# A change to a kernel

A Trainium2 kernel in raw Bass. Each change is traced through the code before it is run; then its result is given, and at the end why.

## The inputs

From the reference program:

~~~python
kernel_name = 'mk_early_fusion_d2_tok_img512_r4_1bf166'
~~~

The reference program's inputs, by name, type and shape:

~~~text
x: float32 [32, 3, 96, 96]
txt: float32 [32, 77, 128]
L0_tok_W_main: float32 [64, 768]
L0_tok_b_main: float32 [64]
L0_tok_W_sx: float32 [16, 768]
L0_tok_b_sx: float32 [16]
L0_tok_W_sy: float32 [16, 768]
L0_tok_b_sy: float32 [16]
L0_tok_ln_g: float32 [128]
L0_tok_ln_b: float32 [128]
L0_attn_qkv1_w: float32 [128, 384]
L0_attn_qkv2_w: float32 [128, 384]
L0_attn_proj_w: float32 [128, 128]
L0_attn_conv1_w: float32 [16, 6]
L0_attn_conv1_b: float32 [16]
L0_attn_conv2_w: float32 [4, 16]
L0_attn_conv2_b: float32 [4]
L0_attn_chain_logit: float32 []
L0_ffn_Wg: float32 [128, 8]
L0_ffn_W1: float32 [8, 128, 256]
L0_ffn_b1: float32 [8, 256]
L0_ffn_W2: float32 [8, 256, 128]
L0_ffn_b2: float32 [8, 128]
L1_attn_Wq: float32 [128, 128]
L1_attn_bq: float32 [128]
L1_attn_Wk: float32 [128, 128]
L1_attn_bk: float32 [128]
L1_attn_Wv: float32 [128, 128]
L1_attn_bv: float32 [128]
L1_attn_Wo: float32 [128, 128]
L1_attn_bo: float32 [128]
L1_attn_rel_k: float32 [137, 16]
L1_attn_rel_v: float32 [137, 16]
L1_ffn_router_w: float32 [128, 8]
L1_ffn_router_b: float32 [8]
L1_ffn_Wi: float32 [8, 128, 512]
L1_ffn_Wh: float32 [8, 128, 512]
L1_ffn_b: float32 [8, 512]
L1_ffn_Wo: float32 [8, 128, 128]
L1_ffn_bo: float32 [8, 128]
~~~

## The kernel

This version passes the check below. Parts that the changes do not touch are left out, as marked.

~~~python
from contextlib import ExitStack, contextmanager
import numpy as np
import concourse.bass as bass
from concourse import mybir
F32 = mybir.dt.float32
F16 = mybir.dt.float16
ALU = mybir.AluOpType
ACT = mybir.ActivationFunctionType
AX_X = mybir.AxisListType.X
B = 32
NT = 36
TX = 77
# ... lines 13 to 20 left out
    def __init__(self, engine, sem, loop=0, per=0):
        self.engine, self.sem, self.base, self.per, self.n = engine, sem, loop * per, per, 0
# ... lines 23 to 49 left out
def after(engine, sem, count):
    if count > 0:
        engine.wait_ge(sem, count)
# ... lines 53 to 69 left out
def norm_and_turn(nc, name, h, hT, ps, ident, eps, hn=None, gate=None, gate_in=None, gate_count=0):
# ... lines 71 to 318 left out
def logic_attention(nc, h, hT, ps, ident, eps, dram, room):
# ... lines 320 to 328 left out
    with Phase(nc, "la") as ph:
# ... lines 330 to 349 left out
        S, ST = sb("S", [N, 4, 2, W]), sb("ST", [N, 2, W])
# ... lines 351 to 359 left out
        names = ("zeroed act_setup dve_setup qk_made qk_ready S_made half_made S_out ST_out top_ready shifted "
                 "conv_made hid_ready gate_made opened_ready PT_made PT1_out PT2_out V_made V_ready prod_made tail_made ln_ready tail_logged "
                 "T_ready chain_made ych_step ych_ready ET_made ET_ready base_made y_step yT_ready out_made added "
# ... lines 363 to 372 left out
        def ok(b):
            return 0 <= b < B
# ... lines 375 to 378 left out
        def banks(bank, parts=N):
# ... lines 380 to 393 left out
        with ph.block() as block:
            @block.sync
            def _(sp):
# ... lines 397 to 423 left out
                for p in range(-3, B):
# ... lines 425 to 439 left out
                    if ok(z):
                        sp.wait_ge(s["ST_out"], 2 * z + 2)
# ... lines 442 to 470 left out
                    if ok(f):
                        pool.wait_ge(s["inv_ready"], f + 1)
                        for i in range(2):
                            x = P[:, f % 2, i, :, 0:N]
                            pool.tensor_tensor(x, x, per_head(inv[:, i * H:(i + 1) * H]), ALU.mult).then_inc(s["P_ready"], 1)
                    if ok(z) and p < 0:
                        shift(z, 0)
                    if ok(z):
                        shift(z, 1)
                    if ok(m):
                        pool.wait_ge(s["E_inv"], m + 1)
                        x = by_head(mix[:, m % 2])
                        pool.tensor_tensor(x, x, per_head(mix_inv[:]), ALU.mult).then_inc(s["E_ready"], 1)
            @block.tensor
            def _(pe):
                def conv(c, g):
                    slot = (G * c + g) % RING
                    if g == G:
                        pe.wait_ge(left_in[c % 2], 16 * (c // 2 + 1))
                    else:
                        pe.wait_ge(ring[slot], 16 * ((G * c + g) // RING + 1))
                    for i in range(4 if g < G else 1):
                        u = 2 * g + i // 2
                        if i == 0 and g == 0:
                            after(pe, s["hid_ready"], UNITS * c)
                            pe.wait_ge(s["ln_ready"], 2 * min(c + 2, B))
                        elif i % 2 == 0 and g:
                            pe.wait_ge(s["hid_ready"], UNITS * c + u - 1)
                        rows = slice(32 * i, 32 * i + 32)
                        for hf in range(2):
                            x = slice(hf * HALF, (hf + 1) * HALF)
                            mm = pe.matmul(ps[64 * hf:64 * hf + 64, CA + i, 0:HALF], w1[rows].rearrange("p r o -> p (r o)"),
                                           left[:, c % 2, x] if g == G else pairs[rows, slot, x], start=True, stop=True)
                        if i % 2 or g == G:
                            mm.then_inc(s["conv_made"], 1)
                def gates(c, g):
                    if g % 2 == 0:
                        after(pe, s["opened_ready"], PAIRS * c + g // 2)
                    if g == 0:
                        after(pe, s["ET_ready"], c - 2)
                        after(pe, s["qk_ready"], min(c + 4, B))
                    if g == 1:
                        after(pe, s["ych_ready"], min(c + 2, B))
                    pe.wait_ge(s["hid_ready"], UNITS * c + (2 * g + 2 if g < G else UNITS))
                    for i in range(4 if g < G else 1):
                        mm = pe.matmul(ps[32 * i:32 * i + 32, GA + g % 2, 0:HALF], w2[:].rearrange("p r c k -> p (r c k)"),
                                       hid[:, (2 * g + i // 2) % 4, i % 2, :], start=True, stop=True)
                    mm.then_inc(s["gate_made"], 1)
                def score(z, i, part):
                    if part == 0:
                        if i == 0:
                            pe.wait_ge(s["qk_ready"], z + 1)
                            after(pe, s["tail_logged"], z - 1)
                            after(pe, s["S_out"], 2 * z)
                            after(pe, s["added"], z - 5)
                            after(pe, s["ST_out"], 2 * z)
                        elif z < 3:
                            if i == 3:
                                after(pe, s["ych_ready"], z - 1)
                        elif i < 3:
                            pe.wait_ge(s["ST_out"], 2 * z + i)
                        else:
                            pe.wait_ge(s["S_out"], 2 * z + 1)
                    else:
                        pe.wait_ge(s["half_made"], 4 * z + i + 1)
                    for t in range(2):
                        for bank in range(2):
                            j = 2 * part + bank
                            rows = slice(32 * j, 32 * j + 32)
                            sides = k[rows, col(t)], q[rows, i % 2, col(t)]
                            mm = pe.matmul(ps[0:N, bank_of(z, i) + bank, col(2 * t + part)], *(sides if i < 2 else sides[::-1]),
                                           start=True, stop=True)
                    mm.then_inc(s["S_made"] if part else s["half_made"], 1)
                def turn_softmax(f, i):
                    pe.wait_ge(s["P_ready"], 2 * f + i + 1)
                    after(pe, s["ln_ready"], 2 * f)
                    if f < 2:
                        pe.wait_ge(s["ST_out"] if i == 0 else s["S_out"], 2 * f + (4 if i == 0 else 3))
                    for hd in range(H):
                        tr = pe.transpose(ps[0:N, (CB, CA)[i] + hd // HB, col(hd % HB)], P[:, f % 2, i, hd, 0:N], ident[0:N, 0:N])
                    tr.then_inc(s["PT_made"], 1)
                def values(f):
                    pe.wait_ge(s["S_out"], 2 * min(f + 2, B))
                    pe.matmul(ps[0:N, X, 0:2 * D], hT[:, f, :], w_v[:], start=True, stop=True).then_inc(s["V_made"], 1)
                def right_product(f):
                    pe.wait_ge(s["PT1_out"], f + 1)
                    for hd in range(H):
                        mm = pe.matmul(ps[0:N, CB + hd // HB, col(hd % HB)], PT[:, 0, col(hd)], P[:, f % 2, 1, hd, 0:N],
                                       start=True, stop=True)
                    mm.then_inc(s["prod_made"], 1)
                def left_product(f):
                    pe.wait_ge(s["PT2_out"], f + 1)
                    pe.wait_ge(s["V_ready"], f + 1)
                    for hd in range(H):
                        bank, at = (CA + hd // 3, hd % 3) if hd < FIRST else (X, hd - FIRST)
                        mm = pe.matmul(ps[0:N, bank, at * PV:(at + 1) * PV], PT[:, 1, col(hd)], P[:, f % 2, 0, hd, :],
                                       start=True, stop=True)
                        if hd == FIRST - 1:
                            mm.then_inc(s["prod_made"], 1)
                    mm.then_inc(s["tail_made"], 1)
# ... lines 571 to 577 stand in the diff
                    tr.then_inc(s["ET_made"], 1)
                def attend(bank, values_of, weights):
                    for t in range(2):
                        for j in range(4):
                            mm = pe.matmul(ps[32 * j:32 * j + 32, bank, col(t)], values_of[:, 32 * j:32 * j + 32],
                                           weights[:, col(2 * j + t)], start=True, stop=True)
                    return mm
                def chain(b):
                    pe.wait_ge(s["tail_logged"], b + 1)
                    after(pe, s["opened_ready"], PAIRS * (b - 1))
                    after(pe, s["ET_ready"], b - 3)
                    attend(GA + 1, T[:], PT[:, 0]).then_inc(s["chain_made"], 1)
                def base(e):
                    pe.wait_ge(s["ET_ready"], e + 1)
                    after(pe, s["added"], e)
                    after(pe, s["S_out"], 2 * min(e + 6, B))
                    attend(Y, V1[:, e % 5], ET[:]).then_inc(s["base_made"], 1)
# ... lines 595 to 601 stand in the diff
                            mm = pe.matmul(ps[:, GA, col(2 * side + t)], w[:, t, :], hT[:, b, :], start=True, stop=True)
                    mm.then_inc(s["qk_made"], 1)
                def output(e):
                    pe.wait_ge(s["yT_ready"], e + 1)
                    pe.matmul(ps[0:N, Y, 256:256 + D], yT[:], w_out[:], start=True, stop=True).then_inc(s["out_made"], 1)
                def turn_rows(k):
                    pe.wait_ge(s["rows_ready"], TURNS.index(k) + 1)
                    if k == 0:
                        pe.wait_ge(s["hid_ready"], UNITS * B)
                    elif k == 4:
                        pe.wait_ge(s["ET_ready"], B)
                    elif k == 6:
                        pe.wait_ge(s["ych_ready"], B)
                    elif k == 7:
                        pe.wait_ge(s["added"], B)
                    for i in range(4):
                        tr = pe.transpose(ps[:, k, i * N:(i + 1) * N], rows[:, 4 * k + i, :], ident[0:N, 0:N])
                    tr.then_inc(s["rows_turned"], 1)
                def gate_rows(k):
                    pe.wait_ge(s["rows_moved"], TURNS.index(k) + 1)
                    for i in range(4):
                        mm = pe.matmul(ps[0:N, k, 4 * N + 8 * i:4 * N + 8 * i + 8], hT[:, 4 * k + i, :], w_gate[:], start=True, stop=True)
                    mm.then_inc(s["gated"], 1)
                pe.wait_ge(consts_in, ALL_IN)
                pe.wait_ge(s["dve_setup"], 6)
                for p in PERIODS:
                    e, f = p - 2, p + 2
                    for g in range(STEPS):
                        if g == 0 and ok(p + 1):
                            chain(p + 1)
                        if ok(p):
                            conv(p, g)
                        if ok(p) and g:
                            gates(p, g - 1)
# ... lines 636 to 647 stand in the diff
                    if p == B:
                        for four in range(4):
                            turn_rows(four)
                            if four >= 2:
                                gate_rows(four - 2)
                        gate_rows(2)
                        gate_rows(3)
                    if p == B + 1:
                        turn_rows(6)
                    if ok(f):
# ... lines 658 to 665 stand in the diff
                turn_rows(5)
                gate_rows(6)
                gate_rows(4)
                turn_rows(7)
                gate_rows(5)
                gate_rows(7)
                pe.wait_ge(s["gated"], 8)
            @block.scalar
            def _(act):
                def units(c, u):
                    act.wait_ge(s["conv_made"], UNITS * c + u + 1)
                    if u >= 4:
                        act.wait_ge(s["gate_made"], STEPS * c + (u - 4) // 2 + 1)
                    else:
                        after(act, s["gate_made"], STEPS * c - (1 if u < 2 else 0))
                    bank, n = (CA, CB)[u % 2], 2 if u < 2 * G else 1
                    act.activation(hid[:, u % 4, 0:n], ps[:, bank:bank + n, 0:HALF], ACT.Gelu_apprx_tanh, bias=b1[:])\
                       .then_inc(s["hid_ready"], 1)
                def open_gates(c, pair):
                    act.wait_ge(s["gate_made"], STEPS * c + 2 * pair + 2)
                    after(act, gates_in[pair % 2], 64 * ((PAIRS * c + pair) // 2))
                    act.activation(opened[:, pair % 2], ps[:, GA:GA + 2, 0:HALF], ACT.Tanh, bias=b2[:], scale=0.5)\
                       .then_inc(s["opened_ready"], 1)
                def turned_scores(z, i):
                    act.wait_ge(s["S_made"], 4 * z + i + 1)
                    if i == 0 and z >= 1:
                        act.wait_ge(S_saved[(z - 1) % 2], 64 * ((z - 1) // 2 + 1))
                    act.activation(as_scored(ST[:, i]), scored(z, i), ACT.Copy).then_inc(s["ST_out"], 1)
                def raise_mix(m):
                    act.wait_ge(s["mixed"], m + 1)
                    act.activation(mix[:, m % 2], mix[:, m % 2], ACT.Exp, scale=0.5).then_inc(s["E_raised"], 1)
                def raise_scores(z):
                    act.wait_ge(s["shifted"], 2 * z + 2)
                    x = P[:, z % 2].rearrange("p i h n -> p (i h) n")[:, :, 0:N]
                    act.activation(x, x, ACT.Exp).then_inc(s["P_raised"], 1)
                def raise_difference(c):
                    act.wait_ge(s["abs_ready"], c + 1)
                    act.activation(soft[:], soft[:], ACT.Exp, scale=-1.0).then_inc(s["abs_raised"], 1)
                def softplus(c):
                    act.wait_ge(s["abs_raised"], c + 1)
                    act.activation(soft[:], soft[:], ACT.Ln, bias=one[0:N]).then_inc(s["soft_logged"], 1)
                def log_right(f):
                    act.wait_ge(s["prod_made"], 2 * f + 1)
                    act.activation(two(Cr[:, f % 3]), banks(CB), ACT.Ln, bias=tiny[0:N]).then_inc(s["ln_ready"], 1)
                def log_left(f):
                    act.wait_ge(s["T_ready"], 2 * f + 1)
                    if f >= 1:
                        act.wait_ge(ln_saved[(f - 1) % 2], 64 * ((f - 1) // 2 + 1))
                    x = ps[0:N, CA:CA + 2, 0:3 * PV].rearrange("p k (h n) -> p k h n", n=PV)
                    act.activation(Cl[:, 0:FIRST * N].rearrange("p (k h n) -> p k h n", k=2, n=N), x[:, :, :, 0:N],
                                   ACT.Ln, bias=tiny[0:N]).then_inc(s["ln_ready"], 1)
                    act.wait_ge(s["T_ready"], 2 * f + 2)
                    x = ps[0:N, X, 0:2 * PV].rearrange("p (h n) -> p h n", n=PV)
                    act.activation(Cl[:, FIRST * N:W].rearrange("p (h n) -> p h n", n=N), x[:, :, 0:N],
                                   ACT.Ln, bias=tiny[0:N]).then_inc(s["tail_logged"], 1)
                def root(n, images):
                    act.wait_ge(s["row_var"], n + 1)
                    act.activation(ln["std"][:, images], ln["var"][:, images], ACT.Sqrt, bias=eps[0:N], scale=1.0 / D)\
                       .then_inc(s["row_std"], 1)
                def scale_rows(k):
                    act.wait_ge(s["row_scale"], 1)
                    if k == 0:
                        act.wait_ge(s["tail_made"], B)
                    for b in range(4 * k, 4 * k + 4):
                        a = act.activation(rows[:, b, :], h[:, b, :], ACT.Identity, bias=ln["offset"][:, b:b + 1],
                                           scale=ln["rstd"][:, b:b + 1])
                    a.then_inc(s["rows_ready"], 1)
                def move_rows(k):
                    act.wait_ge(s["rows_turned"], TURNS.index(k) + 1)
                    act.activation(hT[:, 4 * k:4 * k + 4, :], ps[:, k, 0:4 * N].rearrange("p (b n) -> p b n", n=N),
                                   ACT.Copy).then_inc(s["rows_moved"], 1)
                act.wait_ge(consts_in, ALL_IN)
                signal(act, act.activation(w_chain[:], w_chain[:], ACT.Tanh, scale=0.5), s["act_setup"], 1)
                act.wait_ge(s["dve_setup"], 6)
                for p in PERIODS:
                    m, f, z = p - 1, p + 2, p + 3
                    for u in range(UNITS):
                        if ok(p):
                            units(p, u)
                            if u in (5, 9, 13):
# ... lines 746 to 784 left out
            def _(dve):
# ... lines 786 to 858 left out
                def values(f):
                    dve.wait_ge(s["V_made"], f + 1)
                    dve.tensor_copy(V1[:, f % 5], ps[0:N, X, 0:D])
                    after(dve, s["tail_made"], f - 1)
                    dve.tensor_copy(P[:, f % 2, 0, :, N:PV], ps[0:N, X, D:2 * D].rearrange("p (h d) -> p h d", d=DK)).then_inc(s["V_ready"], 1)
# ... lines 864 to 868 left out
                def turned_mix(e):
                    dve.wait_ge(s["ET_made"], e + 1)
                    after(dve, s["base_made"], e)
                    dve.tensor_copy(two(ET[:]), banks(GA)).then_inc(s["ET_ready"], 1)
                def transported(f):
                    dve.wait_ge(s["prod_made"], 2 * f + 2)
                    after(dve, s["chain_made"], f)
                    dve.tensor_scalar(T[:, 0:FIRST * DK].rearrange("p (k h d) -> p k h d", k=2, d=DK),
                                      ps[0:N, CA:CA + 2, 0:3 * PV].rearrange("p k (h n) -> p k h n", n=PV)[:, :, :, N:PV],
                                      w_chain[:], None, ALU.mult).then_inc(s["T_ready"], 1)
                    dve.wait_ge(s["tail_made"], f + 1)
                    dve.tensor_scalar(T[:, FIRST * DK:D].rearrange("p (h d) -> p h d", d=DK),
                                      ps[0:N, X, 0:2 * PV].rearrange("p (h n) -> p h n", n=PV)[:, :, N:PV],
                                      w_chain[:], None, ALU.mult).then_inc(s["T_ready"], 1)
                def attended(e):
                    dve.wait_ge(s["base_made"], e + 1)
                    after(dve, s["out_made"], e)
                    dve.wait_ge(s["ych_ready"], e + 1)
                    signal(dve, dve.scalar_tensor_tensor(yT[:], ps[:, Y, col(0)], half_mask[:, 0:1], ych[:, e % 4], ALU.mult, ALU.add),
                           s["y_step"], e + 1)
                    dve.scalar_tensor_tensor(yT[:], ps[:, Y, col(1)], half_mask[:, 1:2], yT[:], ALU.mult, ALU.add).then_inc(s["yT_ready"], 1)
                def projected(b):
                    dve.wait_ge(s["qk_made"], b + 1)
                    after(dve, s["S_made"], 4 * b)
                    for i in range(2):
                        dve.tensor_scalar(q[:, i], ps[:, GA, 0:2 * N], which[:, i:i + 1], None, ALU.mult)
                    dve.tensor_copy(k[:], ps[:, GA, 2 * N:4 * N]).then_inc(s["qk_ready"], 1)
                def add_output(e):
                    dve.wait_ge(s["out_made"], e + 1)
                    dve.tensor_tensor(h[:, e, :], ps[0:N, Y, 256:256 + D], h[:, e, :], ALU.add).then_inc(s["added"], 1)
                steps = Steps(dve, s["ln_step"])
                def row_statistics(lo, hi):
                    dve.wait_ge(s["added"], hi)
                    for b in range(lo, hi):
                        dve.bn_stats(ln["stats"][:, b, :], h[:, b, :]).then_inc(s["row_stats"], 1)
                def row_variance(images):
                    dve.wait_ge(s["row_stats"], images.stop)
                    ln_variance(dve, steps, ln, images, s["row_var"])
                def row_scale(n, images):
                    dve.wait_ge(s["row_std"], n + 1)
                    ln_scale(dve, steps, ln, images, s["row_scale"])
                def setup(i, instruction):
                    signal(dve, instruction, s["dve_setup"], i)
                setup(1, dve.memset(one[:], 1.0))
                setup(2, dve.memset(tiny[:], 1e-6))
                dve.wait_ge(consts_in, ALL_IN)
                setup(3, dve.tensor_tensor(w1[:], key_hot[:].unsqueeze(2).broadcast_to([128, 4, 16]),
                                           w1_rows[:].unsqueeze(1).broadcast_to([128, 4, 16]), ALU.mult))
                setup(4, dve.tensor_tensor(w2[:], g_hot[:].rearrange("p (r k) -> p r k", k=2).unsqueeze(2).broadcast_to([128, 4, 4, 2]),
                                           w2_rows[:].unsqueeze(1).unsqueeze(3).broadcast_to([128, 4, 4, 2]), ALU.mult))
                setup(5, dve.tensor_scalar(b2[:], b2[:], 0.5, None, ALU.mult))
                dve.wait_ge(s["act_setup"], 1)
                setup(6, dve.tensor_scalar(w_chain[:], w_chain[:], 0.5, 0.5, ALU.mult, ALU.add))
                for p in PERIODS:
                    m, c, e, f, z = p - 1, p, p - 2, p + 2, p + 3
                    if ok(p + 1):
                        chained(p + 1)
                    if p == B:
                        row_scale(0, slice(0, EARLY))
                    if ok(m):
                        softplus(m)
                        for i in range(1, 6):
                            mixing(m, i)
                    if ok(m):
                        mix_sum(m)
                    if ok(f) and p < 0:
                        sums(f)
                    if ok(z):
                        straight_scores(z, 0)
                    if ok(m):
                        mix_shift(m)
                    if ok(z):
                        top_of(z, 0)
                    if ok(f) and p >= 0:
                        sums(f)
                    if ok(z):
                        straight_scores(z, 1)
                        top_of(z, 1)
                    if ok(c):
                        absolute(c)
                    if p == B - 1:
                        row_statistics(0, EARLY)
                        row_variance(slice(0, EARLY))
# ... lines 952 to 959 stand in the diff
                        turned_mix(e)
                    if ok(f):
# ... lines 962 to 969 stand in the diff
                row_variance(slice(EARLY, B))
                row_scale(1, slice(EARLY, B))
                dve.wait_ge(s["row_scale"], 2)
                for b in range(EARLY, B):
                    x = dve.tensor_scalar(rows[:, b, :], h[:, b, :], ln["rstd"][:, b:b + 1], ln["offset"][:, b:b + 1], ALU.mult, ALU.add)
                x.then_inc(s["rows_ready"], 1)
def expert_choice(nc, h, hT, ps, ident, dram, room):
    E, F, TOP, PLACES = 8, 256, 2 * N // 8, 32
    HALF, Q = B // 2, 4
    GROUPS = HALF // Q
    with Phase(nc, "ec") as ph:
        sb = ph.sb
        hn = room[:, 0:B * D].rearrange("p (b d) -> p b d", b=B)
        w1, b1 = sb("w1", [D, E, F]), sb("b1", [128, E, 2])
        w2, b2 = sb("w2", [128, E, 2, D]), sb("b2", [128, E, D])
        place_no = sb("place_no", [N, PLACES])
        consts_in = ph.sem("consts_in")
        with ph.block() as block:
            @block.sync
            def _(sp):
                sp.dma_start(place_no[:], dram["ec_place_no"].partition_broadcast(N)).then_inc(consts_in, 16)
                sp.dma_start(b1[:], dram["ec_b1"]).then_inc(consts_in, 16)
                sp.dma_start(w1[:], dram["ec_w1"]).then_inc(consts_in, 16)
                sp.dma_start(w2[:], dram["ec_w2"]).then_inc(consts_in, 16)
                sp.dma_start(b2[:].rearrange("p e d -> p (e d)"), dram["ec_b2"].partition_broadcast(128)).then_inc(consts_in, 16)
        gate, place = sb("gate", [N, B, E]), sb("place", [N, B, E])
        peak, total, inv = sb("peak", [N, B]), sb("total", [N, B]), sb("inv", [N, B])
        rows = sb("rows", [128, 2, N])
        left, best = sb("left", [128, 2, N]), sb("best", [128, 2, 4, 8])
        above, equal, rank = sb("above", [128, 2, N]), sb("equal", [128, 2, N]), sb("rank", [128, 2, N])
        room, ones = sb("room", [128, 2]), sb("ones", [128, N])
        hot, weighted = sb("hot", [N, 2, E, Q, PLACES]), sb("weighted", [N, 2, E, Q, PLACES])
        chosen_x = sb("chosen_x", [D, 2, E, HALF, PLACES])
        back = sb("back", [128, 2 * GROUPS, E, N])
        hid = sb("hid", [128, 2, 2, HALF, PLACES])
        result = sb("result", [128, 2 * GROUPS, E, D])
        names = ("shifted raised gate_ready rows_made chosen turned_back place_ready hot_ready weighted_ready "
                 "gathered chosen_x_ready turned back_ready hid_zero hid_made hid_ready out_made out_ready put_back added dve_step").split()
        s = {n: ph.sem(n) for n in names}
        wide = [N, B, E]
        def images(q):
            return slice(Q * q, Q * q + Q)
        with ph.block() as block:
            @block.tensor
            def _(pe):
                def gather(q):
                    pe.wait_ge(s["hot_ready"], q + 1)
                    after(pe, s["chosen_x_ready"], q)
                    for i in range(Q):
                        mm = pe.matmul(ps[:, i // 2, i % 2 * 256:(i % 2 + 1) * 256], hn[:, Q * q + i, :], hot[:, q % 2, :, i, :],
                                       start=True, stop=True)
                    mm.then_inc(s["gathered"], 1)
                def turn(q):
                    pe.wait_ge(s["weighted_ready"], q + 1)
                    after(pe, s["back_ready"], q)
                    for e in range(E):
                        tr = pe.transpose(ps[:, 2 + e // HB, e % HB * N:(e % HB + 1) * N],
                                          weighted[:, q % 2, e].rearrange("p i s -> p (i s)"), ident[0:N, 0:N])
                    tr.then_inc(s["turned"], 1)
                def first(n):
                    k, e = n // E, n % E
                    if e == 0:
                        pe.wait_ge(s["chosen_x_ready"], GROUPS * (k + 1))
                    for c in range(2):
                        after(pe, s["hid_ready"], 2 * n - 1 + c)
                        pe.matmul(ps[:, 4 + c, 0:HALF * TOP], w1[:, e, c * 128:(c + 1) * 128], chosen_x[:, k, e, :, 0:TOP],
                                  start=True, stop=True).then_inc(s["hid_made"], 1)
                def second(n):
                    pe.wait_ge(s["hid_ready"], 2 * n + 2)
                    after(pe, s["out_ready"], n - 1)
                    for g in range(GROUPS):
                        for c in range(2):
                            mm = pe.matmul(ps[:, 6 + n % 2, g * D:(g + 1) * D], hid[:, n % 2, c, images(g)].rearrange("p i s -> p (i s)"),
                                           w2[:, n % E, c, :], start=(c == 0), stop=(c == 1))
                    mm.then_inc(s["out_made"], 1)
                def put_back(q):
                    k = q // GROUPS
                    bank = 4 if q in (5, 7) else 0
                    pe.wait_ge(s["out_ready"], E * (k + 1))
                    pe.wait_ge(s["back_ready"], 2 * GROUPS)
# ... lines 1050 to 1191 left out
def relative_attention(nc, h, hT, ps, ident, eps, dram):
# ... lines 1193 to 1201 left out
    with Phase(nc, "ra") as ph:
# ... lines 1203 to 1244 left out
        with ph.block() as block:
# ... lines 1246 to 1261 left out
            def _(pe):
                def project(c):
                    if c >= 2:
                        pe.wait_ge(s["q_ready"], c - 1)
                        pe.wait_ge(s["kv_ready"], c - 1)
                    bank, images = 3 * (c % 2), hT[:, Q4 * c:Q4 * c + Q4, :].rearrange("p b n -> p (b n)")
                    pe.matmul(ps[:, bank, 0:Q4 * N], w_q[:], images, start=True, stop=True).then_inc(s["q_made"], 1)
                    pe.matmul(ps[:, bank + 1, 0:Q4 * N], w_k[:], images, start=True, stop=True)
                    for i in range(Q4):
                        mm = pe.matmul(ps[0:N, bank + 2, i * D:(i + 1) * D], hT[:, Q4 * c + i, :], w_v[:], start=True, stop=True)
                    mm.then_inc(s["kv_made"], 1)
# ... lines 1273 to 1353 left out
                for c in range(B // Q4):
                    project(c)
# ... lines 1356 to 1943 left out
        ps = ctx.enter_context(nc.psum_tensor("ps", [128, 8, BANK], F32))
# ... lines 1945 to 2048 left out
~~~

## The check

Each version is built for the chip and then run in the instruction-level simulator with its race detector on. The run must end, and the outputs must be finite and agree with the reference within bounds. A version can fail by a data race, a semaphore race, a deadlock, NaN or inf, wrong values, a read of memory that it has not written, or a refusal by the build. The simulator fills memory that was never written with NaN and refuses most reads of bytes that still belong to an earlier tile. The race detector takes semaphore waits and drains, with what follows from them, as order. Queue order serves between TensorE's matmuls and transposes, except in the row-tile case below; on another engine it does not order a compute instruction's write after an earlier compute instruction's read, whatever the distance. It also counts as data races, when nothing orders them, two engines on one PSUM bank and 32-partition quadrant, reads included; two matmuls from different row tiles of one tiling mode into one bank and quadrant; and two Pool instructions in which different Q7 cores both read or both write the same 16 partitions, the cores being counted from each operand's start partition. A wait on an engine's compute instruction covers its earlier compute instructions. Most reads of SBUF or PSUM bytes last written under another tensor's name are refused, padding included.

## Change 1, to the kernel above

~~~diff
--- before.py
+++ after.py
@@ -571,7 +571,7 @@
                 def turn_mix(e):
                     pe.wait_ge(s["E_ready"], e + 1)
                     after(pe, s["opened_ready"], PAIRS * min(e + 3, B))
-                    after(pe, s["qk_ready"], min(e + 6, B))
+                    after(pe, s["qk_ready"], min(e + 7, B))
                     after(pe, s["ych_ready"], min(e + 4, B))
                     for hd in range(H):
                         tr = pe.transpose(ps[0:N, GA + hd // HB, col(hd % HB)], mix[:, e % 2, col(hd)], ident[0:N, 0:N])
@@ -595,7 +595,7 @@
                 def project(b):
                     if 0 < b < 4:
                         pe.wait_ge(s["S_out"], 2 * b)
-                    after(pe, s["ET_ready"], b - 5)
+                    after(pe, s["ET_ready"], b - 6)
                     after(pe, s["opened_ready"], PAIRS * min(b - 3, B))
                     for side, w in enumerate((w_n, w_m)):
                         for t in range(2):
@@ -636,12 +636,16 @@
                         if ok(p + 3):
                             for i, part in SCORED.get(g, ()):
                                 score(p + 3, i, part)
+                    if ok(f):
+                        values(f)
                     if ok(p):
                         gates(p, 7)
                     if ok(f):
                         turn_softmax(f, 0)
                         turn_softmax(f, 1)
-                        values(f)
+                    if ok(p + 4):
+                        project(p + 4)
+                    if ok(f):
                         right_product(f)
                     if ok(e):
                         turn_mix(e)
@@ -658,8 +662,6 @@
                         left_product(f)
                     if ok(e):
                         base(e)
-                    if ok(p + 4):
-                        project(p + 4)
                     if ok(e):
                         output(e)
                 turn_rows(4)
@@ -952,8 +954,10 @@
                     if p == B + 1:
                         row_statistics(EARLY, B - 1)
                     if ok(f):
+                        values(f)
                         turned_softmax(f)
-                        values(f)
+                    if ok(p + 4):
+                        projected(p + 4)
                     if ok(m):
                         mix_total_of(m)
                     if ok(e):
@@ -962,8 +966,6 @@
                         transported(f)
                     if ok(e):
                         attended(e)
-                    if ok(p + 4):
-                        projected(p + 4)
                     if ok(e):
                         add_output(e)
                 row_statistics(B - 1, B)
~~~

### Trace

1. Hunks in diff order.
 - `turn_mix`: `qk_ready` threshold goes from e+6 to e+7 (banks GA, GA+1).
 - `project`: `ET_ready` threshold goes from b-5 to b-6 (bank GA).
 - PE: `values(f)` (bank X, `V_made`) moves above `gates(p, 7)` and both `turn_softmax` calls. `project(p + 4)` moves up between `turn_softmax` and `right_product`, leaving its place after `base(e)`.
 - DVE: `values(f)` (V1, P, `V_ready`) goes before `turned_softmax(f)`. `projected(p + 4)` (q, k, `qk_ready`) goes before `mix_total_of` and leaves its place after `attended`.

2. Is GA safe between project and turn_mix? Take p=2: b=6, e=0. `project(6)` waits `ET_ready` 0 and `opened_ready` PAIRS*3, so the gates of period 2 have been read. `turn_mix(0)` waits `qk_ready` 7, which `projected(6)` raises. At p=10, b=14 and e=8: project waits `ET_ready` 8, meaning `turned_mix(7)` has read GA, and turn_mix(8) waits `qk_ready` 15. At p=28, b=32 is not ok, and `min(26 + 7, B)` is 32. Both thresholds match the new order.

3. Could the new GA waits form a cycle? DVE reaches `projected(p + 4)` after `turned_softmax(f)`, whose transposes PE issued before project. `ET_ready` p-2 comes from the previous period's `turned_mix`. `opened_ready` PAIRS*(p+1) needs `gates(p, 7)`, issued earlier. The order of `open_gates(p, 3)` and `log_right(f)` on ACT is left out. `log_right` waits `prod_made`, now behind project, so this part cannot be closed from the print.

4. Are q and k overwritten too early? `after(dve, s["S_made"], 4 * b)` with b=p+4 asks for every score through z=p+3. The PE scores come before project, so the write-after-read is ordered and the wait is reachable.

5. DVE `values`: P[:, f % 2, 0, :, N:PV] was last read by `left_product(f-2)`, and `tail_made` f-1 covers it. Pool and ACT touch only columns 0:N. V1[f % 5] was last used by `base(p-3)`; `attended(p-3)` waited `base_made` p-2 one period earlier. `left_product` still waits `V_ready` and `PT2_out`. These hold.

6. Is bank X free of the previous left product? For p=5, f=7, `chain(6)` at the period's start waits `tail_logged` 7, which is `log_left(6)`, and that waited `T_ready` 14. Both readers of X are done. At p=-1, f=1, `chain(0)` waits `tail_logged` 1. Closed.

7. Is X free of the scores in a middle period? For z>=3, scores i=1, 2, 3 wait `ST_out` 2z+1, `ST_out` 2z+2 and `S_out` 2z+1. That is the pattern of one reused bank pair. `values` then waits `S_out` 2z+2. Every reader in that pair is ordered.

8. What of z<3? Those in-image waits are skipped, which points to four different bank pairs. `bank_of` is left out, but the waits locate them. `project(b)` for 0<b<4 waits `S_out` 2b, placing i=3 in GA. `turn_softmax(f,1)` into CA waits `S_out` 2f+3 = 2z+1, placing i=2 in CA. `turn_softmax(f,0)` into CB waits `ST_out` 2f+4 = 2z+2, placing i=1 in CB. With eight banks, i=0 has the pair holding X and Y, whose old users `score` guards at i=0 through `tail_logged` and `added`.

9. At p=-2, z=1, f=0, ACT `turned_scores(1,0)` reads that pair and raises `ST_out` to 3. Formerly `turn_softmax(0,0)` waited `ST_out` 4 before `values(0)`. Now `values(0)` waits only `S_out` 2*2=4, a DVE count. PE's last ACT wait on scores was `ST_out` 2 at `score(1,0)`. The same gap occurs at p=-1: `S_out` 6 is awaited, `ST_out` 5 is not.

10. Can `S_out` 4 carry the ACT read? Scores i=2 and 3 of z=1 wait for no `ST_out`. DVE `sums(0)` runs first and presumably waits on `raise_scores(0)`; this helps only if ACT issues `turned_scores(1,0)` before it. The ACT call order is left out. The explicit `ST_out` wait in `turn_softmax(f,0)`, which already follows `P_ready`, suggests that raising does not cover at least the second turned read. No printed line closes the first.

11. The PSUM page of the Trainium skill says that a TensorE write and a ScalarE read on one bank and quadrant collide and must be guarded by bank. Steady state, GA, q, k, V1 and P look ordered. The weak place is the prologue write of X by `values(0)` and `values(1)`, whose `ST_out` order went with the move. Forecast: a data race there, ahead of the less likely deadlock of step 3, with doubt left by the unseen ACT order.

Verdict before the run: it fails with a data race (chance of passing: 42 in 100).

### Result

The version failed with a data race.

~~~text
PsumBankConflict: PSUM bank conflict (core 0): PE WRITE(ps) and the earlier Activation READ(ps) both use PSUM bank 6, partitions 0-31, and nothing orders them: the earlier instruction is Activation instruction #89 and engine PE is only synchronized with Activation instructions through #88.
Prior Instruction I-10822 : ACT Activation wait:S[la_S_saved0]>=64 out=[dt.float32@la_ST_set:[[1808, 113], [113, 2], [226, 4], [1, 113]]] in=[dt.float32@ps_set+3072:[[4096, 113], [512, 2], [1, 452]], 0, 1, 0] func=ActivationFunctionType.Copy  update:S[la_ST_out]++1
Current Instruction I-2777 :  PE Matmult wait:S[la_S_out]>=4 out=[dt.float32@ps_set+3072:[[4096, 113], [1, 256]]] in=[dt.float32@la_w_v_set:[[256, 128], [1, 256]], dt.float32@hT_set:[[3616, 128], [1, 113]]] start_tensor_calc=True stop_tensor_calc=True tile_size=(128, 128) tile_position=(0, 0)  update:S[la_V_made]++1
~~~

## Trying a fix

Step 9 found this: Activation #89 is the i=0 turned read for z=1, and I-2777 is `values(0)` writing bank 6 behind only `la_S_out` >= 4. `ST_out` 3, in general 2f+3 for f<2, must precede that write; `values` is the narrowest place.

~~~diff
--- before.py
+++ after.py
@@ -551,4 +551,6 @@
                     tr.then_inc(s["PT_made"], 1)
                 def values(f):
+                    if f < 2:
+                        pe.wait_ge(s["ST_out"], 2 * f + 3)
                     pe.wait_ge(s["S_out"], 2 * min(f + 2, B))
                     pe.matmul(ps[0:N, X, 0:2 * D], hT[:, f, :], w_v[:], start=True, stop=True).then_inc(s["V_made"], 1)
~~~

`values(0)` and `values(1)` now wait for `ST_out` 3 and 5, the first turned reads of z=1 and z=2. The scores are issued earlier, and `turn_softmax` already needed 4 and 6 before later PE work, so no new cycle appears there. From f=2 the score waits cover the reads. The remaining doubt is a later deadlock: `project` needs the last gates opened before `right_product`, and the ACT order is not printed. Chance of passing: 66 in 100.

The patched version passed the check.

The run confirms the cure: the race is gone and the feared later deadlock did not appear; the patched version was not run on a chip. The waits for `ST_out` 3 and 5 end at the two first turned reads that need the order, so no part of the change is given up. The doubt about ACT's order rested on left-out lines. No hunk of the change was tested alone.

## Why change 1 failed

The deciding rule, in the check and in the Trainium skill's PSUM page, is that a PE write and an ACT read on one bank and quadrant must be ordered. Before the change `turn_softmax` stood ahead of `values` on PE, and its `ST_out` waits gave that order. By that page an overlap on the chip raises `PSUM_COLLISION` and spoils reads; an early matmul overwrites unread scores.

The trace in hindsight. The forecast was right. Step 9 decided it, naming `turned_scores(1,0)` against `values(0)`. Step 8 located the pair from the waits without seeing `bank_of`, and the message agrees on the starting bank. Step 10 rested on left-out lines: that `sums(0)` waits for raising, and where ACT calls `turned_scores`. The message shows that `S_out` 4 does not carry the read; it does not show those lines. Step 3's possible deadlock also stood on unseen ACT order; the patched version keeps the same place for `project(p + 4)` and ends, so it is not there. The f=1 case of step 9 was not reported separately.

To carry over. When a PSUM access is moved ahead of another block on its queue, list the waits in that block and check the first trips by hand, because a prologue with different bank use may have relied on a wait that the moved access's own waits do not imply.
